# A change to a kernel

A Trainium2 kernel in Tile for eight cores. Each change is traced through the code before it is run; then its result is given, and at the end why.

## The inputs

From the reference program:

~~~python
kernel_name = 'mk_flamingo_gated_d1_seqx_r4_59b707'
~~~

The reference program's inputs, by name, type and shape, before any split over the cores:

~~~text
x: bfloat16 [4, 512, 256]
ctx_1024: bfloat16 [4, 512, 256]
g_xattn: bfloat16 [1]
g_ffn: bfloat16 [1]
L0_xattn_wq: bfloat16 [256, 256]
L0_xattn_bq: bfloat16 [256]
L0_xattn_wk: bfloat16 [256, 256]
L0_xattn_bk: bfloat16 [256]
L0_xattn_wv: bfloat16 [256, 256]
L0_xattn_bv: bfloat16 [256]
L0_ffn_Wq: bfloat16 [256, 256]
L0_ffn_Wk_c: bfloat16 [256, 64]
L0_ffn_Wv_c: bfloat16 [256, 64]
L0_ffn_Wk: bfloat16 [64, 256]
L0_ffn_Wv: bfloat16 [64, 256]
L0_ffn_Wo: bfloat16 [256, 256]
L0_ffn_W_shared_in: bfloat16 [256, 1024]
L0_ffn_W_shared_out: bfloat16 [512, 256]
L0_ffn_W1_shared: bfloat16 [256, 1024]
L0_ffn_W2_experts: bfloat16 [8, 512, 256]
L0_ffn_Wg_gate: bfloat16 [256, 2]
L0_ffn_We_gate: bfloat16 [256, 8]
L0_ffn_group_bias: bfloat16 [2]
L0_ffn_expert_bias: bfloat16 [8]
L0_ffn_norm1_w: bfloat16 [256]
L0_ffn_norm2_w: bfloat16 [256]
~~~

## The kernel

This version passes the check below.

~~~python
import contextlib
import numpy as np
import ml_dtypes
import concourse.bass as bass
import concourse.tile as tile
from concourse.masks import make_identity
from concourse import mybir
from concourse.libnrt import (
    PhysicalAddress,
    get_dma_mask_from_physical,
    logical_to_physical_core_id,
)
from concourse.kernels.custom_comms.operand import DstId, remote_transfer
F32 = mybir.dt.float32
F16 = mybir.dt.float16
BF = mybir.dt.bfloat16
AF = mybir.ActivationFunctionType
OP = mybir.AluOpType
AX = mybir.AxisListType
BATCH = ("core_a", "core_b")
def input_shard_spec():
    return {
        "x": (BATCH, "hbm", None),
        "ctx_1024": (BATCH, None, None),
    }
def _tables():
    ident = np.eye(128)
    mask = np.zeros((128, 4, 128), np.float32)
    for h in range(8):
        mask[h * 16:(h + 1) * 16, h % 4, :] = 1
    p = np.arange(128) % 16
    inv = 1.0 / 10000.0 ** (np.arange(0, 16, 2, dtype=np.float32) / 16)
    ang = np.arange(512, dtype=np.float32)[None, :] * inv[p // 2][:, None].astype(np.float32)
    rope = np.stack([np.cos(ang), np.sin(ang)], 1).reshape(128, 2, 2, 256)
    rope = np.ascontiguousarray(rope.transpose(2, 0, 1, 3)).astype(np.float32)
    return ident, mask, rope
def _engines(mask, n, skip=0):
    es = [e for e in range(16) if mask >> e & 1 and not skip >> e & 1][:n]
    assert len(es) == n
    return sum(1 << e for e in es)
SHIFT1 = 10.0
SHIFT2 = 40.0
SUM_MAX = 1e25
class Kern:
    def __init__(self, tc, ins, outs):
        self.tc, self.nc, self.ins, self.outs = tc, tc.nc, ins, outs
    def load(self):
        nc, ins, cp = self.nc, self.ins, self.cp
        _, mask, rope = _tables()
        t = lambda shape, dt, name: cp.tile(shape, dt, name=name)
        I = lambda k: ins["L0_xattn_" + k]
        Fn = lambda k: ins["L0_ffn_" + k]
        bc = lambda ap, n: ap[:].rearrange("(o n) -> o n", o=1).broadcast_to([128, n])
        rows = lambda ap: ap[:, :].rearrange("(c p) o -> p c o", p=128)
        self.x_bf = t([128, 2, 256], BF, "x_bf")
        nc.sync.dma_start(out=self.x_bf[:], in_=ins["x"][0].rearrange("(c p) d -> p c d", p=128))
        self.wnat = {k: t([128, 2, 256], BF, "n" + k) for k in ("wk", "wq", "wv")}
        nc.scalar.dma_start(out=self.wnat["wk"][:], in_=rows(I("wk")))
        nc.sync.dma_start(out=self.wnat["wq"][:], in_=rows(I("wq")))
        self.ctx = t([128, 4, 256], BF, "ctx")
        nc.sync.dma_start(out=self.ctx[:], in_=ins["ctx_1024"][0].rearrange("(c p) d -> p c d", p=128))
        self.bias = t([128, 3, 256], BF, "bias")
        nc.sync.dma_start(out=self.bias[:, 1, :], in_=bc(I("bk"), 256))
        nc.sync.dma_start(out=self.bias[:, 0, :], in_=bc(I("bq"), 256))
        self.mask = t([128, 4, 128], F16, "mask")
        nc.sync.dma_start(out=self.mask[:], in_=nc.inline_tensor(mask.astype(np.float16), name="hmask")[:])
        nc.sync.dma_start(out=self.wnat["wv"][:], in_=rows(I("wv")))
        nc.sync.dma_start(out=self.bias[:, 2, :], in_=bc(I("bv"), 256))
        self.warm = t([128, 1], F32, "warm")
        nc.vector.memset(self.warm[:], 0.0)
        nc.scalar.activation(self.warm[:], self.warm[:], AF.Exp)
        self.ident = t([128, 128], BF, "ident")
        make_identity(nc, self.ident[:])
        self.identh = t([128, 128], F16, "identh")
        nc.gpsimd.tensor_copy(self.identh[:], self.ident[:])
        self.eps = t([128, 1], F32, "eps")
        nc.vector.memset(self.eps[:], 1e-6)
        self.mhalf = t([128, 2], F32, "mhalf")
        nc.gpsimd.memset(self.mhalf[:], -0.5)
        self.avg = t([128, 1], BF, "avg")
        nc.vector.memset(self.avg[:], 1.0 / 128)
        self.idle = t([128, 512], BF, "idle")
        nc.vector.memset(self.idle[:], 0.0)
        self.keep_warm(6)
        self.one = t([128, 1], BF, "one")
        nc.vector.memset(self.one[:], 1.0)
        self.g = t([128, 2], BF, "g")
        self.tg = t([128, 2], F32, "tg")
    def load_weights(self):
        nc = self.nc
        rows = lambda ap: ap[:, :].rearrange("(c p) o -> p c o", p=128)
        self.Wc = self.cp.tile([128, 2, 128], BF, name="Wc")
        nc.sync.dma_start(out=self.Wc[:, :, 0:64], in_=rows(self.ins["L0_ffn_Wk_c"]))
        nc.sync.dma_start(out=self.Wc[:, :, 64:128], in_=rows(self.ins["L0_ffn_Wv_c"]))
    def load_late(self):
        nc, ins, cp = self.nc, self.ins, self.cp
        rope = _tables()[2]
        t = lambda shape, dt, name: cp.tile(shape, dt, name=name)
        Fn = lambda k: ins["L0_ffn_" + k]
        bc = lambda ap, n: ap[:].rearrange("(o n) -> o n", o=1).broadcast_to([128, n])
        rows = lambda ap: ap[:, :].rearrange("(c p) o -> p c o", p=128)
        self.Wkv = t([128, 256], BF, "Wkv")
        nc.sync.dma_start(out=self.Wkv[0:64, :], in_=Fn("Wk")[:, :])
        nc.sync.dma_start(out=self.Wkv[64:128, :], in_=Fn("Wv")[:, :])
        self.Wq = t([128, 2, 256], BF, "Wq")
        nc.sync.dma_start(out=self.Wq[:], in_=rows(Fn("Wq")))
        self.rope = t([128, 2, 256], F32, "rope")
        half = nc.sync.partition_id() % 2
        rt = nc.inline_tensor(rope, name="ropetab")
        nc.sync.dma_start(out=self.rope[:], in_=rt[bass.ds(half, 1)].rearrange("o p a t -> (o p) a t"))
        self.Wo = t([128, 2, 256], BF, "Wo")
        nc.sync.dma_start(out=self.Wo[:], in_=rows(Fn("Wo")))
        nc.gpsimd.dma_start(out=self.g[:, 0:1], in_=bc(ins["g_xattn"], 1))
        nc.gpsimd.dma_start(out=self.g[:, 1:2], in_=bc(ins["g_ffn"], 1))
        self.n1 = t([128, 256], BF, "n1")
        nc.gpsimd.dma_start(out=self.n1[:], in_=bc(Fn("norm1_w"), 256))
        self.n2 = t([128, 256], BF, "n2")
        nc.gpsimd.dma_start(out=self.n2[:], in_=bc(Fn("norm2_w"), 256))
        self.Wg = t([128, 2, 10], BF, "Wg")
        nc.gpsimd.dma_start(out=self.Wg[:, :, 0:2], in_=rows(Fn("Wg_gate")))
        nc.gpsimd.dma_start(out=self.Wg[:, :, 2:10], in_=rows(Fn("We_gate")))
        self.gb = t([128, 10], BF, "gb")
        nc.gpsimd.dma_start(out=self.gb[:, 0:2], in_=bc(Fn("group_bias"), 2))
        nc.gpsimd.dma_start(out=self.gb[:, 2:10], in_=bc(Fn("expert_bias"), 8))
        self.W1 = t([128, 2, 1024], BF, "W1")
        nc.sync.dma_start(out=self.W1[:], in_=rows(Fn("W1_shared")))
        self.Ws = t([128, 2, 1024], BF, "Ws")
        nc.sync.dma_start(out=self.Ws[:], in_=rows(Fn("W_shared_in")))
        self.Wso = t([128, 4, 256], BF, "Wso")
        nc.sync.dma_start(out=self.Wso[:], in_=rows(Fn("W_shared_out")))
        self.W2 = t([128, 8, 4, 256], BF, "W2")
        for j in range(4):
            nc.sync.dma_start(
                out=self.W2[:, 2 * j:2 * j + 2], in_=Fn("W2_experts")[2 * j:2 * j + 2].rearrange("e (c p) d -> p e c d", p=128))
    def evac(self, eng, dst, src, scale=1.0):
        nc = self.nc
        if eng == "act":
            nc.scalar.activation(dst, src, AF.Copy, scale=scale)
        elif scale == 1.0:
            nc.vector.tensor_copy(dst, src)
        else:
            nc.vector.tensor_scalar(dst, src, scale, None, op0=OP.mult)
    def wtile(self, shape, dt, name):
        return self.wp.tile(shape, dt, name=name, tag="w")
    def stile(self, shape, dt, name):
        return self.scp.tile(shape, dt, name=name, tag="s")
    def ftile(self, shape, dt, name):
        return self.fp.tile(shape, dt, name=name, tag="f")
    def otile(self, shape, dt, name):
        return self.op.tile(shape, dt, name=name, tag="o")
    def transpose2(self, dst, src, eng, ps=None):
        nc = self.nc
        if ps is None:
            ps = self.wtile([128, 2, 128], F16, "tps")
        for c in range(2):
            nc.tensor.transpose(ps[:, c, :], src[:, c * 128:(c + 1) * 128], self.identh[:])
        self.evac(eng, dst, ps[:])
    def qblocks(self, dst, qT, grp):
        src = qT.rearrange("p (o t) -> p o t", o=1).broadcast_to([128, 4, 128])
        self.nc.vector.tensor_tensor(dst[:, grp], src, self.mask[:], op=OP.mult)
    def keep_warm(self, n):
        ps = self.wtile([128, 512], F32, "warm_ps")
        for _ in range(n):
            self.nc.tensor.matmul(ps[:], lhsT=self.idle[:, 0:128], rhs=self.idle[:], start=True, stop=True)
    def pad(self, i, n, cols=512):
        if i not in self.score:
            self.score[i] = self.stile([128, 8, 128], F32, "s_ps")
        for _ in range(n):
            self.nc.tensor.matmul(self.score[i][:, 0:cols // 128, :], lhsT=self.idle[:, 0:128], rhs=self.idle[:, 0:cols],
                                  start=True, stop=True)
    def S(self, i, pad=0):
        nc = self.nc
        qblk, grp, kt, _, _, _, shift = self.steps[i]
        self.pad(i, min(pad, 1), pad)
        s = self.score.pop(i)
        for a in range(2):
            r = slice(64 * a, 64 * a + 64)
            nc.tensor.matmul(s[:, 4 * a:4 * a + 4, :], lhsT=kt()[r], rhs=qblk()[r, grp, :, :], start=True, stop=True)
        p = self.pp.tile([128, 8, 128], BF, name="p_sb")
        self.exp = nc.scalar.activation(p[:], s[:], AF.Exp, bias=-shift).ins
        self.probs[i] = p
    def P(self, i):
        nc = self.nc
        _, grp, _, v, o_ps, first, _ = self.steps[i]
        p = self.probs.pop(i)
        for h in range(8):
            nc.tensor.matmul(o_ps()[:, h, :], lhsT=p[:, h, :], rhs=v()[:, grp * 8 + h, :],
                             start=first and h == 0, stop=True, skip_group_check=True)
    def normalized(self, o, o_ps, grp, slot):
        nc = self.nc
        rc = self.rcs[:, slot, grp * 8:grp * 8 + 8].rearrange("p (h o) -> p h o", o=1)
        nc.vector.reciprocal(rc, o_ps[:, :, 16:17])
        nc.vector.tensor_tensor(o.rearrange("p (h e) -> p h e", h=8), o_ps[:, :, 0:16],
                                rc.broadcast_to([128, 8, 16]), op=OP.mult)
    def start(self):
        tc, nc = self.tc, self.nc
        t = lambda shape, dt, name: self.cp.tile(shape, dt, name=name)
        self.rcs = t([128, 4, 16], F32, "rcs")
        st = t([128, 2, 6], F32, "bst")
        mv = t([128, 2, 2], F32, "bmv")
        rs = t([128, 2], F32, "brs")
        for qt in range(2):
            nc.vector.bn_stats(st[:, qt, :], self.x_bf[:, qt, :])
        for qt in range(2):
            nc.vector.bn_aggr(mv[:, qt, :], st[:, qt, :])
        nc.vector.tensor_scalar(rs[:], mv[:, :, 1], 1e-5, None, op0=OP.add)
        self.pow0 = nc.gpsimd.tensor_tensor(rs[:], rs[:], self.mhalf[:], op=OP.pow).ins
        wT = {}
        wT["wk"] = self.wtrans("wk", self.wtile, "dve")
        wT["wq"] = self.wtrans("wq", self.wtile, "act")
        ctxT = [t([128, 2, 256], BF, "ctxT%d" % i) for i in range(2)]
        xn = [t([128, 256], F16, "xn%d" % i) for i in range(2)]
        xnT = [t([128, 2, 128], F16, "xnT%d" % i) for i in range(2)]
        def context(half):
            ps = self.stile([128, 2, 256], BF, "cps")
            for ic in range(2):
                for c in range(2):
                    nc.tensor.transpose(ps[:, ic, c * 128:(c + 1) * 128],
                                        self.ctx[:, 2 * half + c, ic * 128:(ic + 1) * 128], self.ident[:])
            self.evac("act", ctxT[half][:], ps[:])
        for qt in range(2):
            nc.vector.tensor_scalar(xn[qt][:], self.x_bf[:, qt, :], mv[:, qt, 0:1], rs[:, qt:qt + 1],
                                    op0=OP.subtract, op1=OP.mult)
        context(0)
        self.transpose2(xnT[0][:], xn[0][:], "dve", self.otile([128, 2, 128], F16, "xps"))
        bps = self.wtile([128, 4], F32, "bps")
        bcol = t([128, 4], F32, "bcol")
        for j in range(4):
            nc.tensor.matmul(bps[:, j:j + 1], lhsT=self.bias[:, j // 2, (j % 2) * 128:(j % 2 + 1) * 128], rhs=self.avg[:],
                             start=True, stop=True, skip_group_check=True)
        nc.vector.tensor_copy(bcol[:], bps[:])
        context(1)
        kT = [t([128, 512], F16, "kT%d" % g) for g in range(2)]
        qT = [[t([128, 128], F16, "qT%d%d" % (g, i)) for i in range(2)] for g in range(2)]
        self.qblk = [[t([128, 2, 4, 128], F16, "qblk%d%d" % (a, i)) for i in range(2)] for a in range(2)]
        self.kT1 = kT
        self.v1 = [t([128, 16, 17], BF, "v%d" % c) for c in range(4)]
        for c in range(4):
            nc.gpsimd.memset(self.v1[c][:, :, 16:17], 1.0)
        for qt in range(2):
            nc.gpsimd.memset(self.vv[qt][0][:, :, 16:17], 1.0)
        def queries(grp, qt):
            ps = self.wtile([128, 128], F32, "pq")
            for ic in range(2):
                nc.tensor.matmul(ps[:], lhsT=wT["wq"][:, ic, grp * 128:(grp + 1) * 128], rhs=xnT[qt][:, ic, :],
                                 start=(ic == 0), stop=(ic == 1))
            nc.vector.tensor_scalar(qT[grp][qt][:], ps[:], bcol[:, grp:grp + 1], 0.25, op0=OP.add, op1=OP.mult)
            self.qblocks(self.qblk[0][qt], qT[grp][qt][:], grp)
        def keys(grp, half, eng):
            ps = self.wtile([128, 256], F32, "pk")
            for ic in range(2):
                nc.tensor.matmul(ps[:], lhsT=wT["wk"][:, ic, grp * 128:(grp + 1) * 128], rhs=ctxT[half][:, ic, :],
                                 start=(ic == 0), stop=(ic == 1))
            dst, b = kT[grp][:, half * 256:(half + 1) * 256], bcol[:, 2 + grp:3 + grp]
            if eng == "act":
                nc.scalar.activation(dst, ps[:], AF.Identity, bias=b)
            else:
                nc.vector.tensor_scalar(dst, ps[:], b, None, op0=OP.add)
        def values(c):
            ps = (self.wtile if c >= 2 else self.otile)([128, 256], F32, "pv")
            for ic in range(2):
                nc.tensor.matmul(ps[:], lhsT=ctxT[c // 2][:, ic, (c % 2) * 128:(c % 2 + 1) * 128], rhs=wT["wv"][:, ic, :],
                                 start=(ic == 0), stop=(ic == 1))
            nc.vector.tensor_tensor(self.v1[c][:, :, 0:16], ps[:].rearrange("p (h e) -> p h e", h=16),
                                    self.bias[:, 2, :].rearrange("p (h e) -> p h e", h=16), op=OP.add)
        queries(0, 0)
        keys(0, 0, "act")
        keys(0, 1, "act")
        queries(1, 0)
        ps = self.otile([128, 2, 128], BF, "pwc")
        for ic in range(2):
            nc.tensor.transpose(ps[:, ic, :], self.Wc[:, ic, :], self.ident[:])
        self.WcT = t([128, 2, 128], BF, "WcT")
        self.evac("act", self.WcT[:], ps[:])
        self.S(0)
        self.S(1)
        wT["wv"] = self.wtrans("wv", self.otile, "dve")
        keys(1, 0, "dve")
        keys(1, 1, "dve")
        self.S(2)
        values(0)
        values(1)
        values(2)
        self.S(3)
        self.P(0)
        values(3)
        self.S(4)
        self.P(1)
        self.transpose2(xnT[1][:], xn[1][:], "dve")
        self.S(5, 384)
        queries(0, 1)
        queries(1, 1)
        self.S(6)
        self.P(2)
        self.P(3)
    def wtrans(self, k, pool, eng):
        nc = self.nc
        ps = pool([128, 2, 256], BF, "wps")
        for oc in range(2):
            for ic in range(2):
                nc.tensor.transpose(ps[:, ic, oc * 128:(oc + 1) * 128],
                                    self.wnat[k][:, oc, ic * 128:(ic + 1) * 128], self.ident[:])
        w = self.cp.tile([128, 2, 256], BF, name="T" + k)
        self.evac(eng, w[:], ps[:])
        return w
    def compose(self):
        nc = self.nc
        with self.tc.issue_after(self.exp):
            nc.scalar.activation(self.tg[:], self.g[:], AF.Tanh)
        t = lambda shape, dt, name: self.cp.tile(shape, dt, name=name)
        pair = lambda ap: ap.rearrange("p (a two) -> p a two", two=2)
        self.Wqr = t([128, 2, 2, 256], BF, "Wqr")
        with self.tc.issue_after(self.pow0):
            for ic in range(2):
                nc.gpsimd.tensor_scalar(self.Wqr[:, ic, 0, :], self.Wq[:, ic, :], 0.25, None, op0=OP.mult)
                d, s = pair(self.Wqr[:, ic, 1, :]), pair(self.Wqr[:, ic, 0, :])
                nc.gpsimd.tensor_scalar(d[:, :, 0], s[:, :, 1], -1.0, None, op0=OP.mult)
                nc.gpsimd.tensor_copy(d[:, :, 1], s[:, :, 0])
        self.Wkr = t([128, 2, 2, 256], F16, "Wkr")
        self.Wvf = t([128, 2, 256], F16, "Wvf")
        for ic in range(2):
            ps = self.wtile([128, 256], F32, "pwk")
            nc.tensor.matmul(ps[:], lhsT=self.WcT[0:64, ic, :], rhs=self.Wkv[0:64, :], start=True, stop=True)
            nc.vector.tensor_copy(self.Wkr[:, ic, 0, :], ps[:])
            d, s = pair(self.Wkr[:, ic, 1, :]), pair(self.Wkr[:, ic, 0, :])
            nc.gpsimd.tensor_scalar(d[:, :, 0], s[:, :, 1], -1.0, None, op0=OP.mult)
            nc.gpsimd.tensor_copy(d[:, :, 1], s[:, :, 0])
            ps = self.wtile([128, 256], F32, "pwv")
            nc.tensor.matmul(ps[:], lhsT=self.WcT[64:128, ic, :], rhs=self.Wkv[64:128, :], start=True, stop=True)
            nc.vector.tensor_copy(self.Wvf[:, ic, :], ps[:])
            yield
        self.n2g = t([128, 256], F32, "n2g")
        with self.tc.issue_after(self.pow):
            nc.gpsimd.tensor_scalar(self.n2g[:], self.n2[:], self.tg[:, 1:2], None, op0=OP.mult)
    def middle(self, qt, exchange=True):
        nc, sp = self.nc, self.sp
        ev = "act" if qt else "dve"
        x1 = self.x1[qt]
        st = sp.tile([128, 2, 6], F32, name="cst")
        o = sp.tile([128, 256], F32, name="o_sb")
        for grp in range(2):
            gs = slice(grp * 128, (grp + 1) * 128)
            self.normalized(o[:, gs], self.o1[qt, grp], grp, qt)
            nc.vector.scalar_tensor_tensor(x1[:, gs], o[:, gs], self.tg[:, 0:1], self.x_bf[:, qt, gs], op0=OP.mult, op1=OP.add)
            nc.vector.bn_stats(st[:, grp, :], x1[:, gs])
            if grp == 0:
                yield
        mv = sp.tile([128, 2], F32, name="cmv")
        nc.vector.bn_aggr(mv[:], st[:])
        rs = sp.tile([128, 1], F32, name="crs")
        nc.vector.tensor_scalar(rs[:], mv[:, 1:2], 1e-5, None, op0=OP.add)
        self.pow = nc.gpsimd.tensor_tensor(rs[:], rs[:], self.mhalf[:, 0:1], op=OP.pow).ins
        srch = sp.tile([128, 256], F16, name="srch")
        nc.vector.tensor_scalar(srch[:], x1[:], mv[:, 0:1], rs[:], op0=OP.subtract, op1=OP.mult)
        yield
        srcT = sp.tile([128, 2, 128], F16, name="srcT")
        self.transpose2(srcT[:], srch[:], "dve")
        yield
        rt = self.rope[:, :, qt * 128:(qt + 1) * 128]
        kown, vown = self.kk[qt][0], self.vv[qt][0]
        for g, n in [(0, 2)] if qt == 0 else [(0, 1), (1, 1)]:
            self.rotated(kown, self.Wkr, srcT, rt, g, n)
        yield
        ps = self.wtile([128, 256], F32, "pv2")
        for ic in range(2):
            nc.tensor.matmul(ps[:], lhsT=srcT[:, ic, :], rhs=self.Wvf[:, ic, :], start=(ic == 0), stop=(ic == 1))
        self.evac(ev, vown[:, :, 0:16], ps[:].rearrange("p (h e) -> p h e", h=16))
        if exchange:
            self.send([qt], self.cc.sems[qt])
        yield
        q2T = sp.tile([128, 2, 128], F16, name="q2T")
        self.rotated(q2T, self.Wqr, srcT, rt, 0, 2)
        for grp in range(2):
            self.qblocks(self.qblk[1][qt], q2T[:, grp, :], grp)
        nc.gpsimd.tensor_scalar(self.src[qt][:], x1[:], mv[:, 0:1], rs[:], op0=OP.subtract, op1=OP.mult)
    def rotated(self, dst, w, srcT, rt, g0, n):
        nc = self.nc
        ps = self.wtile([128, n, 2, 128], F32, "prot")
        for g in range(n):
            for a in range(2):
                for ic in range(2):
                    nc.tensor.matmul(ps[:, g, a, :], lhsT=w[:, ic, a, (g0 + g) * 128:(g0 + g + 1) * 128], rhs=srcT[:, ic, :],
                                     start=(ic == 0), stop=(ic == 1), skip_group_check=True)
        m = self.sp.tile([128, n, 2, 128], F16, name="rot%d" % n)
        rt = rt.rearrange("p (o a) t -> p o a t", o=1).broadcast_to([128, n, 2, 128])
        nc.vector.tensor_tensor(m[:], ps[:], rt, op=OP.mult)
        nc.vector.tensor_tensor(dst[:, g0:g0 + n, :], m[:, :, 0, :], m[:, :, 1, :], op=OP.add)
    def arms(self):
        for arm in self.tc.SwitchCoreId([mybir.EngineType.Pool], n=256):
            par = arm.node_id_4 & 1
            phys = [logical_to_physical_core_id(arm.logical - arm.logical % 8 + r, par, trn_type="TRN2") for r in range(8)]
            yield arm, phys, arm.logical % 8
    def send(self, qts, sem):
        cc = self.cc
        for arm, phys, me in self.arms():
            pa = PhysicalAddress.from_phys(phys[me ^ 1])
            mask = get_dma_mask_from_physical(phys[me], phys[me ^ 1])
            to = [DstId(rid=arm.pa.rid, pnc=pa.pnc)]
            m1 = _engines(mask, 8)
            m2 = _engines(mask, 8, m1)
            for qt in qts:
                (kown, koth), (vown, voth) = self.kk[qt], self.vv[qt]
                cc.remote_dma_fused([
                    remote_transfer(dst_ids=to, dma_engine_mask=m1, remote_sem=sem.sem, src=kown[:], dst=koth[:]),
                    remote_transfer(dst_ids=to, dma_engine_mask=m2, remote_sem=sem.sem, src=vown[:], dst=voth[:]),
                ])
        cc.wait_inc(sem, 16 * len(qts), acquire=[a for qt in qts for a in (self.kk[qt][1][:], self.vv[qt][1][:])])
    def rms_scale(self, u, name, eng):
        nc, sp = self.nc, self.sp
        junk = sp.tile([128, 256], BF, name="junk")
        ss = sp.tile([128, 1], F32, name="ss" + name)
        if eng == "act":
            nc.scalar.activation(junk[:], u, AF.Square, scale=1.0 / 16, accum_out=ss[:])
        else:
            nc.vector.scalar_tensor_tensor(junk[:], u, 1.0 / 256, u, op0=OP.mult, op1=OP.mult, accum_out=ss[:])
        rs = sp.tile([128, 1], F32, name="rr" + name)
        nc.vector.tensor_scalar(rs[:], ss[:], 1e-6, None, op0=OP.add)
        nc.gpsimd.tensor_tensor(rs[:], rs[:], self.mhalf[:, 0:1], op=OP.pow)
        return rs
    def behind(self):
        return self.tc.issue_after(self.hold) if self.hold is not None else contextlib.nullcontext()
    def swiglu(self, w, fT, name, pool):
        nc, sp = self.nc, self.sp
        ps = []
        for a in range(2):
            p = (self.wtile if self.fp is None else self.ftile)([128, 4, 128], F32, name + "ab"[a])
            for c in range(4):
                for ic in range(2):
                    nc.tensor.matmul(p[:, c, :], lhsT=w[:, ic, a * 512 + c * 128:a * 512 + (c + 1) * 128],
                                     rhs=fT[:, ic, :], start=(ic == 0), stop=(ic == 1), skip_group_check=True)
            ps.append(p)
            if a == 0:
                th = sp.tile([128, 4, 128], F32, name="th")
                with self.behind():
                    nc.scalar.activation(th[:], ps[0][:], AF.Tanh, scale=0.5)
                yield
        h = sp.tile([128, 4, 128], BF, name="hT" + name)
        u = sp.tile([128, 4, 128], F32, name="su")
        nc.vector.scalar_tensor_tensor(u[:], th[:], 1.0, ps[0][:], op0=OP.add, op1=OP.mult)
        if pool:
            bb = sp.tile([128, 4, 128], F32, name="bb")
            self.half = nc.scalar.activation(bb[:], ps[1][:], AF.Copy, scale=0.5).ins
            nc.gpsimd.tensor_tensor(h[:], u[:], bb[:], op=OP.mult)
        else:
            nc.vector.scalar_tensor_tensor(h[:], u[:], 0.5, ps[1][:], op0=OP.mult, op1=OP.mult)
        return h
    def gates(self, fT, tile):
        nc, sp = self.nc, self.sp
        ps = tile([128, 10], F32, "pg")
        for ic in range(2):
            nc.tensor.matmul(ps[:], lhsT=fT[:, ic, :], rhs=self.Wg[:, ic, :], start=(ic == 0), stop=(ic == 1))
        lg = sp.tile([128, 10], F32, name="lg")
        nc.vector.tensor_tensor(lg[:], ps[:], self.gb[:], op=OP.add)
        yield
        ng = sp.tile([128, 1], F32, name="ng")
        nc.vector.tensor_reduce(ng[:], lg[:, 0:2], axis=AX.X, op=OP.max, negate=True)
        pen = sp.tile([128, 2], F32, name="pen")
        nc.vector.tensor_scalar(pen[:, 0:1], lg[:, 0:1], lg[:, 1:2], -1e30, op0=OP.is_lt, op1=OP.mult)
        nc.vector.tensor_scalar(pen[:, 1:2], lg[:, 0:1], lg[:, 1:2], -1e30, op0=OP.is_ge, op1=OP.mult)
        eg = sp.tile([128, 2], F32, name="eg")
        sg = sp.tile([128, 1], F32, name="sg")
        with self.behind():
            nc.scalar.activation(eg[:], lg[:, 0:2], AF.Exp, bias=ng[:], accum_out=sg[:])
        le = sp.tile([128, 2, 4], F32, name="le")
        nc.vector.tensor_tensor(le[:], lg[:, 2:10].rearrange("p (a b) -> p a b", a=2),
                                pen[:].rearrange("p (a o) -> p a o", o=1).broadcast_to([128, 2, 4]), op=OP.add)
        lef = le[:].rearrange("p a b -> p (a b)")
        yield
        m8 = sp.tile([128, 8], F32, name="m8")
        nc.vector.max(m8[:], lef)
        yield
        ne = sp.tile([128, 1], F32, name="ne")
        nc.vector.tensor_scalar(ne[:], m8[:, 0:1], -1.0, None, op0=OP.mult)
        nc.vector.memset(m8[:, 2:8], 3e38)
        ee = sp.tile([128, 8], F32, name="ee")
        se = sp.tile([128, 1], F32, name="se")
        with self.behind():
            self.gate = nc.scalar.activation(ee[:], lef, AF.Exp, bias=ne[:], accum_out=se[:]).ins
        rep = sp.tile([128, 8], F32, name="rep")
        nc.vector.match_replace(out=rep[:], in_to_replace=m8[:], in_values=lef, imm_value=3.3e38)
        yield
        den = sp.tile([128, 1], F32, name="den")
        nc.vector.tensor_tensor(den[:], sg[:], se[:], op=OP.mult)
        nc.vector.reciprocal(den[:], den[:])
        keep = sp.tile([128, 8], F32, name="keep")
        nc.vector.scalar_tensor_tensor(keep[:], rep[:], 3.2e38, ee[:], op0=OP.is_ge, op1=OP.mult)
        yield
        w = sp.tile([128, 8], F32, name="wexp")
        nc.vector.tensor_scalar(w[:], keep[:], den[:], None, op0=OP.mult)
        self.wexp = w
    def ffn(self, qt):
        nc, sp = self.nc, self.sp
        ev = "act" if qt else "dve"
        tile = self.wtile
        sa = sp.tile([128, 256], F16, name="sa")
        for grp in range(2):
            self.normalized(sa[:, grp * 128:(grp + 1) * 128], self.o2[qt, grp], grp, 2 + qt)
            yield
        saT = sp.tile([128, 2, 128], F16, name="saT")
        self.transpose2(saT[:], sa[:], "dve", tile([128, 2, 128], F16, "tps"))
        yield
        ps = tile([128, 256], F32, "po")
        for ic in range(2):
            nc.tensor.matmul(ps[:], lhsT=saT[:, ic, :], rhs=self.Wo[:, ic, :], start=(ic == 0), stop=(ic == 1))
        u = sp.tile([128, 256], F32, name="u1")
        nc.vector.tensor_tensor(u[:], ps[:], self.src[qt][:], op=OP.add)
        yield
        rs = self.rms_scale(u[:], "a", ev)
        f = sp.tile([128, 256], F16, name="f16")
        nc.vector.scalar_tensor_tensor(f[:], u[:], rs[:], self.n1[:], op0=OP.mult, op1=OP.mult)
        fT = sp.tile([128, 2, 128], F16, name="fT")
        self.transpose2(fT[:], f[:], ev, tile([128, 2, 128], F16, "tps"))
        yield
        half = self.swiglu(self.W1, fT, "h1", False)
        next(half)
        for _ in self.gates(fT, tile):
            pass
        w = self.wexp
        yield
        h = yield from half
        yield
        acc = sp.tile([128, 256], F32, name="acc")
        expert = lambda ep, e0, n: [nc.tensor.matmul(ep, lhsT=h[:, c, :], rhs=self.W2[:, e0:e0 + n, c, :],
                                                     start=(c == 0), stop=(c == 3)) for c in range(4)]
        ys = []
        def pairs():
            for b in range(3):
                ep = self.ftile([128, 2, 256], F32, "pe")[:, :, :]
                expert(ep, 2 * b, 2)
                for j in range(2):
                    e = 2 * b + j
                    if b != 2:
                        y = sp.tile([128, 256], F16, name="ye%d" % e)
                        nc.scalar.activation(y[:], ep[:, j, :], AF.Copy, scale=w[:, e:e + 1])
                        ys.append(y)
                    elif j == 0:
                        nc.vector.tensor_scalar(acc[:], ep[:, j, :], w[:, e:e + 1], None, op0=OP.mult)
                    else:
                        nc.vector.scalar_tensor_tensor(acc[:], ep[:, j, :], w[:, e:e + 1], acc[:], op0=OP.mult, op1=OP.add)
                yield
        sh = yield from self.swiglu(self.Ws, fT, "h2", True)
        if qt == 1:
            dm = sp.tile([128, 1], F32, name="dm")
            with self.tc.issue_after(self.half), self.tc.issue_after(self.gate):
                nc.scalar.activation(dm[:], self.eps[:], AF.Sqrt)
        yield
        yield from pairs()
        ps = self.otile([128, 256], F32, "psh")
        nc.tensor.matmul(ps[:], lhsT=self.identh[:], rhs=f[:], start=True, stop=False)
        for c in range(4):
            nc.tensor.matmul(ps[:], lhsT=sh[:, c, :], rhs=self.Wso[:, c, :], start=False, stop=False)
        for i, y in enumerate(ys):
            nc.tensor.matmul(ps[:], lhsT=self.identh[:], rhs=y[:], start=False, stop=(i == 3))
        e6 = self.ftile([128, 256], F32, "pe")[:, :]
        expert(e6, 6, 1)
        nc.vector.tensor_tensor(acc[:], ps[:], acc[:], op=OP.add)
        nc.vector.scalar_tensor_tensor(acc[:], e6, w[:, 6:7], acc[:], op0=OP.mult, op1=OP.add)
        yield
        e7 = self.ftile([128, 256], F32, "pe")[:, :]
        expert(e7, 7, 1)
        nc.vector.scalar_tensor_tensor(acc[:], e7, w[:, 7:8], acc[:], op0=OP.mult, op1=OP.add)
        if qt == 0:
            rs = self.rms_scale(acc[:], "b", "dve")
        else:
            ss = sp.tile([128, 1], F32, name="ssb1")
            junk = sp.tile([128, 256], BF, name="junk")
            nc.scalar.activation(junk[:], acc[:], AF.Square, scale=1.0 / 16, accum_out=ss[:])
            sq = sp.tile([128, 1], F32, name="sqb")
            nc.scalar.activation(sq[:], ss[:], AF.Sqrt, bias=self.eps[:])
            rs = sp.tile([128, 1], F32, name="rsb")
            nc.vector.reciprocal(rs[:], sq[:])
        z = sp.tile([128, 256], F32, name="z")
        nc.vector.tensor_tensor(z[:], acc[:], self.n2g[:], op=OP.mult)
        nc.vector.scalar_tensor_tensor(self.yout[qt][:], z[:], rs[:], self.x1[qt][:], op0=OP.mult, op1=OP.add)
    def collect(self, qt, sem, every):
        cc = self.cc
        for arm, phys, me in self.arms():
            pa = PhysicalAddress.from_phys(phys[0])
            mask = _engines(get_dma_mask_from_physical(phys[me], phys[0]), 8)
            cc.remote_dma(every[:, me], self.yout[qt][:], remote_sem=sem, pid=pa.pnc,
                          routing_id=arm.pa.rid, dma_engine_mask=mask)
            if me == 0:
                cc.wait_inc(sem, 64, acquire=[every[:]])
    def store(self, every, eng):
        nc, tc = self.nc, self.tc
        out = self.outs[0][:, :, :].rearrange("a b d -> (a b d)").rearrange("(r c p d) -> c p r d", r=8, c=2, p=128)
        with tc.If(nc.partition_id() == 0):
            for qt in range(2):
                eng.dma_start(out=out[qt], in_=every[qt][:])
    def check_sums(self):
        nc, cc = self.nc, self.cc
        t = lambda shape, dt, name: self.cp.tile(shape, dt, name=name)
        rcs = self.rcs[:].rearrange("p a b -> p (a b)")
        ok = t([128, 64], F32, "ok")
        nc.vector.tensor_scalar(ok[:], rcs, 1.0 / SUM_MAX, None, op0=OP.is_ge)
        both = t([128, 64], F32, "okboth")
        cnt = t([128, 1], F32, "okcnt")
        nc.vector.scalar_tensor_tensor(both[:], rcs, SUM_MAX, ok[:], op0=OP.is_le, op1=OP.mult, accum_out=cnt[:])
        cntb = t([128, 1], BF, "okcntb")
        nc.vector.tensor_copy(cntb[:], cnt[:])
        ps = self.wtile([1, 1], F32, "okps")
        nc.tensor.matmul(ps[:], lhsT=cntb[:], rhs=self.one[:], start=True, stop=True)
        mine = t([1, 16], F32, "okmine")
        nc.vector.tensor_copy(mine[:], ps[:].broadcast_to([1, 16]))
        cc.remote_dma_broadcast_einops(self.okall[:], mine[:], remote_sem=cc.sems[4], repeat="R p f -> S p R f")
    def redo_if_unsafe(self):
        nc, tc, cc = self.nc, self.tc, self.cc
        t = lambda shape, dt, name: self.cp.tile(shape, dt, name=name)
        cc.wait_inc(cc.sems[4], 16, acquire=[self.okall[:]])
        tot = t([1, 1], F32, "oktot")
        nc.vector.tensor_reduce(tot[:], self.okall[:, :, 0], axis=AX.X, op=OP.add)
        bad = t([1, 1], mybir.dt.int32, "bad")
        nc.vector.tensor_scalar(bad[:], tot[:], 8 * 128 * 64 - 0.5, None, op0=OP.is_lt)
        rv = nc.values_load(bad[0:1, 0:1], min_val=0, max_val=1)
        with tc.If(rv > 0):
            self.redo()
    def attend_exact(self, qblk, kts, vts):
        nc, sp = self.nc, self.sp
        o_ps = [self.otile([128, 8, 17], F32, "o_ps") for _ in range(2)]
        for h in range(16):
            s = self.ftile([128, 512], F32, "sx")
            for j, kt in enumerate(kts):
                r = slice(h % 8 // 4 * 64, h % 8 // 4 * 64 + 64)
                nc.tensor.matmul(s[:, j * 128:(j + 1) * 128], lhsT=qblk[r, h // 8, h % 4, :],
                                 rhs=kt[h // 8][r], start=(j == 0), stop=(j == 3), skip_group_check=True)
            mx = sp.tile([128, 1], F32, name="mx")
            nc.vector.tensor_reduce(mx[:], s[:], axis=AX.X, op=OP.max, negate=True)
            p = sp.tile([128, 512], BF, name="px")
            nc.scalar.activation(p[:], s[:], AF.Exp, bias=mx[:])
            pt = self.wtile([128, 4, 128], BF, "ptx")
            for j in range(4):
                nc.tensor.transpose(pt[:, j, :], p[:, j * 128:(j + 1) * 128], self.ident[:])
            ptb = sp.tile([128, 4, 128], BF, name="ptx_sb")
            nc.vector.tensor_copy(ptb[:], pt[:])
            for j in range(4):
                nc.tensor.matmul(o_ps[h // 8][:, h % 8, :], lhsT=ptb[:, j, :], rhs=vts[j][:, h, :],
                                 start=(j == 0), stop=(j == 3), skip_group_check=True)
        return o_ps
    def redo(self):
        cc = self.cc
        chunk = lambda g, c: self.kT1[g][:, c * 128:(c + 1) * 128]
        for qt in range(2):
            self.o1[qt, 0], self.o1[qt, 1] = self.attend_exact(self.qblk[0][qt], [[chunk(g, c) for g in range(2)] for c in range(4)], self.v1)
            for _ in self.middle(qt, False):
                pass
        self.send([0, 1], cc.sems[5])
        kts = [[self.kk[q][o][:, g, :] for g in range(2)] for o in range(2) for q in range(2)]
        vts = [self.vv[q][o] for o in range(2) for q in range(2)]
        for qt in range(2):
            self.o2[qt, 0], self.o2[qt, 1] = self.attend_exact(self.qblk[1][qt], kts, vts)
            for _ in self.ffn(qt):
                pass
        for qt in range(2):
            self.collect(qt, cc.sems[6 + qt], self.every[2 + qt])
        self.store(self.every[2:4], self.nc.gpsimd)
    def run(self):
        nc = self.nc
        t = lambda shape, dt, name: self.cp.tile(shape, dt, name=name)
        self.x1 = [t([128, 256], F32, "x1_%d" % i) for i in range(2)]
        self.src = [t([128, 256], F32, "src%d" % i) for i in range(2)]
        self.hold = None
        self.o1, self.o2, self.probs, self.score, self.steps = {}, {}, {}, {}, []
        def acc(store, *key):
            def get():
                if key not in store:
                    store[key] = self.otile([128, 8, 17], F32, "o_ps")
                return store[key]
            return get
        for qt in range(2):
            for grp in range(2):
                for c in range(4):
                    self.steps.append((lambda qt=qt: self.qblk[0][qt], grp,
                                       lambda grp=grp, c=c: self.kT1[grp][:, c * 128:(c + 1) * 128],
                                       lambda c=c: self.v1[c], acc(self.o1, qt, grp), c == 0, SHIFT1))
        order = [[(kq, oth, grp) for kq in range(2) for oth in range(2) for grp in range(2)],
                 [(kq, oth, grp) for grp in range(2) for kq in range(2) for oth in range(2)]]
        for qt in range(2):
            for kq, oth, grp in order[qt]:
                self.steps.append((lambda qt=qt: self.qblk[1][qt], grp,
                                   lambda kq=kq, oth=oth, grp=grp: self.kk[kq][oth][:, grp, :],
                                   lambda kq=kq, oth=oth: self.vv[kq][oth], acc(self.o2, qt, grp),
                                   (kq, oth) == (0, 0), SHIFT2))
        self.spool = self.tc.psum_pool(name="sps", bufs=2)
        self.scp = self.spool.__enter__()
        E = mybir.EngineType
        S, P = self.S, self.P
        with self.tc.manual_schedule(engines={E.Activation, E.DVE, E.PE, E.Pool, E.SP}):
            self.load()
            self.load_weights()
            self.start()
            self.load_late()
        with self.tc.manual_schedule(engines={E.PE}):
            m = [self.middle(0), self.middle(1)]
            comp = self.compose()
            f = [self.ffn(0), self.ffn(1)]
            def go(g, n=1):
                for _ in range(n):
                    next(g, None)
            extras = {
                7: [(m[0], 1)], 9: [(m[0], 1)],
                11: [(m[0], 1)], 12: [(m[0], 1)], 13: [(m[0], 1)], 14: [(m[0], 1)], 15: [(m[1], 1)],
                17: [(m[1], 1)], 24: [(f[0], 1)], 25: [(f[0], 2)], 26: [(f[0], 1)], 29: [(f[0], 1), (f[1], 1)],
            }
            pads = {i: 384 for i in [10, 15, 16, 18, 22, 23, 24, 27, 28, 30]}
            early = [9, 17, 25, 29]
            for i in range(7, 32):
                if i in early:
                    P(i - 2)
                if i == 7:
                    go(comp)
                if i != 21:
                    S(i, pads.get(i, 0))
                if i == 7:
                    P(4)
                if i == 8:
                    go(comp)
                if i not in early + [20, 21]:
                    P(i - 2)
                for g, n in extras.get(i, []):
                    go(g, n)
                if i == 19:
                    P(18)
                    go(m[1])
                    self.pad(20, 1)
                    go(m[1])
                    P(19)
                    go(m[1])
                if i == 20:
                    S(21)
                    go(m[1])
                    go(comp)
            self.hold = self.exp
            go(f[0], 2)
            self.hold = None
            P(30)
            P(31)
            go(f[1])
            self.spool.__exit__(None, None, None)
            with self.tc.psum_pool(name="fps", bufs=4) as self.fp:
                for j, (k, n) in enumerate([(0, 2), (1, 1), (0, 1), (1, 1), (0, 2), (1, 1), (0, 1), (1, 2), (0, 1), (1, 2),
                                            (1, 20)]):
                    go(f[k], n)
                    if j == 5:
                        self.check_sums()
                for qt in range(2):
                    self.collect(qt, self.cc.sems[2 + qt], self.every[qt])
                self.store(self.every[0:2], nc.sync)
        with self.tc.psum_pool(name="xps", bufs=4) as self.fp:
            self.redo_if_unsafe()
def kernel(tc, ins, outs):
    nc = tc.nc
    k = Kern(tc, ins, outs)
    with (
        tc.sbuf_pool(name="const", bufs=1) as k.cp,
        tc.sbuf_pool(name="work", bufs=2) as k.sp,
        tc.sbuf_pool(name="probs", bufs=6) as k.pp,
        tc.psum_pool(name="wps", bufs=2) as k.wp,
        tc.psum_pool(name="ops", bufs=2) as k.op,
    ):
        k.fp = None
        t = lambda shape, dt, name: k.cp.tile(shape, dt, name=name)
        k.kk = [[t([128, 2, 128], F16, "k%d%d" % (i, a)) for a in range(2)] for i in range(2)]
        k.vv = [[t([128, 16, 17], BF, "vv%d%d" % (i, a)) for a in range(2)] for i in range(2)]
        k.every = [t([128, 8, 256], BF, "every%d" % i) for i in range(4)]
        k.yout = [t([128, 256], BF, "yout%d" % i) for i in range(2)]
        k.okall = t([1, 8, 16], F32, "okall")
        shared = [k.okall[:], *[a[:] for a in k.every], *[k.kk[i][1][:] for i in range(2)], *[k.vv[i][1][:] for i in range(2)]]
        with tc.collective(replica_groups=[list(range(8))], shared_outs=shared, sems=8) as k.cc:
            k.run()
~~~

## The check

Each version is built for the chip and then run in the instruction-level simulator with its race detector on. The run must end, and the outputs must be finite and agree with the reference within bounds. A version can fail by a data race, a semaphore race, a deadlock, NaN or inf, wrong values, a read of memory that it has not written, or a refusal by the build. The simulator fills memory that was never written with NaN and refuses most reads of bytes that still belong to an earlier tile. Tile gives a tile its slot at its first write; tiles of one tag take their slots in the order in which the code first writes them, while other ready work may be reordered; a deadlock over slots is found when the kernel is built.

## Change 1, to the kernel above

~~~diff
--- before.py
+++ after.py
@@ -155,9 +155,9 @@
         for c in range(2):
             nc.tensor.transpose(ps[:, c, :], src[:, c * 128:(c + 1) * 128], self.identh[:])
         self.evac(eng, dst, ps[:])
-    def qblocks(self, dst, qT, grp):
+    def qblocks(self, dst, qT, grp, eng=None):
         src = qT.rearrange("p (o t) -> p o t", o=1).broadcast_to([128, 4, 128])
-        self.nc.vector.tensor_tensor(dst[:, grp], src, self.mask[:], op=OP.mult)
+        (eng or self.nc.vector).tensor_tensor(dst[:, grp], src, self.mask[:], op=OP.mult)
     def keep_warm(self, n):
         ps = self.wtile([128, 512], F32, "warm_ps")
         for _ in range(n):
@@ -245,7 +245,7 @@
                 nc.tensor.matmul(ps[:], lhsT=wT["wq"][:, ic, grp * 128:(grp + 1) * 128], rhs=xnT[qt][:, ic, :],
                                  start=(ic == 0), stop=(ic == 1))
             nc.vector.tensor_scalar(qT[grp][qt][:], ps[:], bcol[:, grp:grp + 1], 0.25, op0=OP.add, op1=OP.mult)
-            self.qblocks(self.qblk[0][qt], qT[grp][qt][:], grp)
+            self.qblocks(self.qblk[0][qt], qT[grp][qt][:], grp, nc.gpsimd if (grp, qt) == (1, 1) else None)
         def keys(grp, half, eng):
             ps = self.wtile([128, 256], F32, "pk")
             for ic in range(2):
@@ -361,17 +361,21 @@
         for g, n in [(0, 2)] if qt == 0 else [(0, 1), (1, 1)]:
             self.rotated(kown, self.Wkr, srcT, rt, g, n)
         yield
-        ps = self.wtile([128, 256], F32, "pv2")
-        for ic in range(2):
-            nc.tensor.matmul(ps[:], lhsT=srcT[:, ic, :], rhs=self.Wvf[:, ic, :], start=(ic == 0), stop=(ic == 1))
-        self.evac(ev, vown[:, :, 0:16], ps[:].rearrange("p (h e) -> p h e", h=16))
-        if exchange:
-            self.send([qt], self.cc.sems[qt])
-        yield
-        q2T = sp.tile([128, 2, 128], F16, name="q2T")
-        self.rotated(q2T, self.Wqr, srcT, rt, 0, 2)
-        for grp in range(2):
-            self.qblocks(self.qblk[1][qt], q2T[:, grp, :], grp)
+        def values():
+            ps = self.wtile([128, 256], F32, "pv2")
+            for ic in range(2):
+                nc.tensor.matmul(ps[:], lhsT=srcT[:, ic, :], rhs=self.Wvf[:, ic, :], start=(ic == 0), stop=(ic == 1))
+            self.evac(ev, vown[:, :, 0:16], ps[:].rearrange("p (h e) -> p h e", h=16))
+            if exchange:
+                self.send([qt], self.cc.sems[qt])
+        def queries():
+            q2T = sp.tile([128, 2, 128], F16, name="q2T")
+            self.rotated(q2T, self.Wqr, srcT, rt, 0, 2)
+            for grp in range(2):
+                self.qblocks(self.qblk[1][qt], q2T[:, grp, :], grp)
+        for part in [queries, values] if qt == 0 else [values, queries]:
+            part()
+            yield
         nc.gpsimd.tensor_scalar(self.src[qt][:], x1[:], mv[:, 0:1], rs[:], op0=OP.subtract, op1=OP.mult)
     def rotated(self, dst, w, srcT, rt, g0, n):
         nc = self.nc
@@ -433,7 +437,7 @@
                 th = sp.tile([128, 4, 128], F32, name="th")
                 with self.behind():
                     nc.scalar.activation(th[:], ps[0][:], AF.Tanh, scale=0.5)
-                yield
+            yield
         h = sp.tile([128, 4, 128], BF, name="hT" + name)
         u = sp.tile([128, 4, 128], F32, name="su")
         nc.vector.scalar_tensor_tensor(u[:], th[:], 1.0, ps[0][:], op0=OP.add, op1=OP.mult)
@@ -511,13 +515,11 @@
         fT = sp.tile([128, 2, 128], F16, name="fT")
         self.transpose2(fT[:], f[:], ev, tile([128, 2, 128], F16, "tps"))
         yield
-        half = self.swiglu(self.W1, fT, "h1", False)
-        next(half)
+        h = yield from self.swiglu(self.W1, fT, "h1", False)
+        yield
         for _ in self.gates(fT, tile):
             pass
         w = self.wexp
-        yield
-        h = yield from half
         yield
         acc = sp.tile([128, 256], F32, name="acc")
         expert = lambda ep, e0, n: [nc.tensor.matmul(ep, lhsT=h[:, c, :], rhs=self.W2[:, e0:e0 + n, c, :],
@@ -698,10 +700,10 @@
                     next(g, None)
             extras = {
                 7: [(m[0], 1)], 9: [(m[0], 1)],
-                11: [(m[0], 1)], 12: [(m[0], 1)], 13: [(m[0], 1)], 14: [(m[0], 1)], 15: [(m[1], 1)],
+                12: [(m[0], 1)], 13: [(m[0], 1)], 14: [(m[0], 1)], 15: [(m[0], 1)], 16: [(m[0], 1), (m[1], 1)],
                 17: [(m[1], 1)], 24: [(f[0], 1)], 25: [(f[0], 2)], 26: [(f[0], 1)], 29: [(f[0], 1), (f[1], 1)],
             }
-            pads = {i: 384 for i in [10, 15, 16, 18, 22, 23, 24, 27, 28, 30]}
+            pads = {i: 384 for i in [10, 11, 12, 16, 18, 22, 23, 24, 27, 28, 30]}
             early = [9, 17, 25, 29]
             for i in range(7, 32):
                 if i in early:
@@ -731,17 +733,18 @@
                     go(comp)
             self.hold = self.exp
             go(f[0], 2)
-            self.hold = None
             P(30)
             P(31)
             go(f[1])
+            go(f[0], 2)
+            self.hold = None
             self.spool.__exit__(None, None, None)
             with self.tc.psum_pool(name="fps", bufs=4) as self.fp:
-                for j, (k, n) in enumerate([(0, 2), (1, 1), (0, 1), (1, 1), (0, 2), (1, 1), (0, 1), (1, 2), (0, 1), (1, 2),
-                                            (1, 20)]):
+                for k, n in [(0, 2), (1, 1), (0, 2), (1, 1), (0, 2), (1, 1)]:
                     go(f[k], n)
-                    if j == 5:
-                        self.check_sums()
+                self.check_sums()
+                for k, n in [(0, 1), (1, 4), (0, 1), (1, 20)]:
+                    go(f[k], n)
                 for qt in range(2):
                     self.collect(qt, self.cc.sems[2 + qt], self.every[qt])
                 self.store(self.every[0:2], nc.sync)
~~~

### Trace

1. The hunks in order.
- `qblocks` gains `eng`. `queries(1, 1)` in `start` passes `nc.gpsimd`, which touches `qT11`, `mask` and `qblk01`, all in SBUF.
- `middle` splits its tail into `values` and `queries`. It runs them in an order that depends on qt, with a `yield` after each, and the Pool write of `self.src[qt]` follows. It touches tag "w" in `wps`, `kk`, `vv`, `qblk[1]` and `src`.
- `swiglu` yields after both halves a=0 and a=1.
- `ffn` finishes swiglu h1 before `gates`.
- `extras` and `pads` move the `m[0]` calls and the first `m[1]` call.
- The tail advances `f[0]` two more times before the score pool closes, and `check_sums` moves out of the loop.

2. Is Pool legal for the new `qblocks`? The operands are `qT[1][1]`, the broadcast mask and `qblk[0][1][:, 1]`, all F16 in SBUF. The Trainium skill's PSUM page bars GpSimd only from PSUM, and none of these lies there. The writer of `qT[1][1]` is DVE's `nc.vector.tensor_scalar(qT[grp][qt][:], ...)`, traced just before. The first reader is S(12), through `qblk()[r, grp, :, :]`. Tile makes the semaphores for both edges. This part is sound.

3. How many `next` calls does the new `middle` take? The pause points are:
- y1 after group 0 of the loop (`if grp == 0: yield`).
- y2 after `srch`.
- y3 after `transpose2(srcT...)`.
- y4 after `rotated(kown...)`.
- y5 after the first `part()`.
- y6 after the second `part()`.

Call 7 then resumes behind y6 and runs `nc.gpsimd.tensor_scalar(self.src[qt][:], x1[:], ...)`. The old body had five yields, so call 6 ran the queries and the `src` write together. The new body needs one call more.

4. `m[0]` is counted by hand from `extras`: i=7, 9, 12, 13, 14, 15, 16, which is seven calls.
- Call 4 at 13 makes `kk[0][0]`.
- Call 5 at 14 runs `queries` and makes `qblk[1][0]`.
- Call 6 at 15 runs `values` and the send.
- Call 7 at 16 writes `src[0]`.

S(16) comes at i=16 and needs the key and the qblk from 13 and 14. P(16) comes at i=18 and needs `vv[0][0]` from 15. `Wqr` comes from `go(comp)` at i=7. The qt=0 side is complete.

5. `m[1]` is counted the same way. `extras` gives i=16 one call and i=17 one call. The block `if i == 19` holds three `go(m[1])`, and the block `if i == 20` holds one. The total is 2+3+1 = 6. The calls reach these points:
- Call 1 at 16 reaches y1.
- Call 2 at 17 reaches y2.
- Calls 3, 4 and 5 at 19 reach y3, y4 and y5 (values sent).
- Call 6 at 20 runs `queries` and stops at y6.

Is there a seventh call? `extras` 24, 25, 26 and 29 name only `f[0]` and `f[1]`. The tail calls `go(f[0], 2)`, `go(f[1])`, `go(f[0], 2)`, and then `go(f[k], n)`, where `f` is the ffn list. None of them advances `m[1]`. A generator left suspended does not run the statements after its yield, and discarding it does not run them either. So the main path never emits the write of `self.src[1]`.

6. Does anything else write `src[1]` before its reader? `self.src` is made in `run` by `t([128, 256], F32, "src%d" % i)` with no memset. Its only writer is that line in `middle`. The other caller is `redo`, with `for _ in self.middle(qt, False): pass`, which does drain the generator. But `redo` sits inside `tc.If(rv > 0)` after both collects, later in the code than the reader, and it is skipped when the sums are safe.

The reader is in `ffn`: `nc.vector.tensor_tensor(u[:], ps[:], self.src[qt][:], op=OP.add)`. For `f[1]` the calls are i=29 (group 0), the tail `go(f[1])` (group 1), the first (1,1) in the fps loop (saT), and the second (1,1), which is the `po` step. That fourth call reads `src[1]`, [128, 256] F32, with no earlier write. In Tile a tile takes its slot at its first write, so this read comes before the tile has any written bytes. Read as it stands, the memory is NaN fill. This is a certain fault on every schedule.

7. The remaining places, first the `f[0]` count. Calls at 24 (1), 25 (2), 26 (1), 29 (1) and the tail (2) make 7. Call 6 ends after h1 half a and call 7 after half b, both in `wps` tag "w", which has 2 slots. `go(f[1])` next runs only `normalized`, which takes no "w" tile. Calls 8 and 9 then compute h, which reads both halves and frees them, and run `gates`, whose `pg` takes a "w" slot. No slot waits on a later release.

8. Is the accumulator tag "o" (2 slots) still safe with the shifted middle?
- `o1[1,0]` is first written by P(8) at i=10. It needs `o1[0,0]` read, which is done at call 1, i=7.
- `o1[1,1]` by P(12) at 14 needs `o1[0,1]`, read at i=9 after the early P(7).
- `o2[0,0]` by P(16) at 18 needs `o1[1,0]`, read at i=16.
- `o2[0,1]` by P(17) at 19 needs `o1[1,1]`, read at 17 after the early P(15).

No cycle forms.

9. `check_sums` runs after f[0] and f[1] have each made their `rcs` slots: `normalized` for qt=1 group 1 ran at the tail's `go(f[1])`. All 64 columns are written. `hold` stays `self.exp` through the gates of f[0]. That exp belongs to S(31), traced earlier, so the edge points forward.

10. Weighing. The scheduling moves and the Pool `qblocks` hold. The extra yield in `middle` costs `m[1]` its last statement: six calls meet six yields, so `src[1]` is never written before `ffn(1)` adds it. The expected first failure is a read of memory never written. The less likely guises are a build refusal over a tile without a slot, or NaN reported in `u`. A data race or merely wrong finite values are not expected ahead of it.

Verdict before the run: it reads memory that it has not written, or goes out of bounds (chance of passing: 3 in 100).

### Result

The version read memory that it had not written, or went out of bounds.

~~~text
concourse.bass_interp.WorkerFailure: Worker process crashed during simulation: 1 (exit code 1), 2 (exit code 1), 5 (exit code 1), 6 (exit code 1), 7 (exit code 1), 8 (exit code 1)
Worker 1 raised RuntimeError: Attempt to read data for sbuf tensor src1_130 (id: 24) accessed memory that's uninitialized
(The other workers' errors are in this exception's `raised`, and on stderr.)
~~~

## Trying a fix

Steps 5 and 6 found this fault. Worker 1's `src1_130` is `self.src[1]`, left unwritten by six `go(m[1])` calls against six yields. The repair supplies the seventh call at `i == 20`, where the old body wrote it; `m[0]` and `redo` already run to the end.

~~~diff
--- before.py
+++ after.py
@@ -730,5 +730,5 @@
                 if i == 20:
                     S(21)
-                    go(m[1])
+                    go(m[1], 2)
                     go(comp)
             self.hold = self.exp
~~~

The seventh call emits the Pool write of `src[1]` at i=20, long before the fourth call of `f[1]` reads it. It reads `x1`, `mv` and `rs`, all written by then, and takes no PSUM slot. `go(comp)` still follows, as before the change. The remaining risk is a fault behind this read in the new tail; recounting its "w", "f" and "o" slots shows no cycle, so a pass is expected. Chance of passing: 91 in 100.

The patched version passed the check.

The pass confirms that the missing seventh call was the fault: `go(m[1], 2)` at `i == 20` cures it by emitting the write before `f[1]` reads it, and gives up no part of the change. The detector reported nothing in the new tail; the patched version was not run on a chip. Another place to mend is the `yield` behind the second `part()`, which could go. The Pool `qblocks` was not tested alone.

## Why change 1 failed

The deciding rule, that statements after a `yield` need one more `next`, is Python's rule for generators; the counts come from the code. Before the change no `yield` stood between the queries and the write, so the call that made the queries also made the write.

By the code a chip would be harmed too: the residual in `u` would hold leftover SBUF bytes unless `redo` ran.

The trace in hindsight. The forecast was right. Step 5 decided it, counting six calls against the seven that step 3 requires; step 6 found the reader and the absence of another writer. Both counts stand on recount, as do the seven calls of `m[0]` in step 4 and the nine of `f[0]` in step 7.

One detail is false. Step 2 says "the broadcast mask"; `qblocks` broadcasts `qT` to `[128, 4, 128]`, while `self.mask[:]` already has that shape. The legality finding there does not depend on it.

The Pool `qblocks`, the slots of tags "w" and "o" and the `check_sums` moved out of the loop stand unchanged in the patched version, which passed. The trace named no second fault.

To carry over. When a change adds a `yield` to a generator that a fixed table of `next` calls drives, recount the calls for every instance against its pauses, and check that statements after the last `yield` are reached before their results are read.
